# Transformer stack of attention, mixture-of-experts and FP4 feed-forward layers

A Trainium2 kernel in raw Bass, and a series of changes to it. Each change is traced through the code, then its result is given.

The kernel runs as stages separated by `barrier`, and every engine executes its own instruction stream inside a stage. In an attention stage (`w` 0 or 1) the work is cut into units `U = n * NU + u`: the tensor engine forms scores in PSUM banks 0 and 1, the vector engine adds the table `TT[w]` and takes the row extreme, the scalar engine takes the exponential with its row sum, and the vector engine normalises. The tensor engine then transposes the probabilities into banks 2 and 3, the scalar engine copies them out, and `pv` and `y` finish the block, while the pool engine prepares queries, and keys (`w == 0`) or values (`w == 1`), for the next one. Buffers such as `SS`, `PP`, `QP0` and `QP1` are rotated by slot index, and counting semaphores, with values taken from `U`, `n` or `i`, order producers, consumers and reuse. Large scratch areas are carved out of `W1` and `W2`, which also hold the expert weights in other stages.

## The inputs

The reference program's inputs, by name, type and shape:

~~~text
L0_attn_x: float32 [4, 512, 128]
L0_attn_qkv_w: float32 [3072, 128]
L0_attn_out_w: float32 [128, 1024]
L0_attn_bias_p: float32 [16, 1, 1]
L0_attn_bias_a: float32 [16, 1, 1]
L0_attn_rope_freqs: float32 [32]
L0_ffn_gate_w: float32 [32, 128]
L0_ffn_gate_b: float32 [32]
L0_ffn_w1: float32 [32, 129, 512]
L0_ffn_w2: float32 [32, 513, 128]
L1_attn_Wq: float32 [128, 128]
L1_attn_Wk: float32 [128, 128]
L1_attn_Wv: float32 [128, 128]
L1_attn_Wo: float32 [128, 128]
L1_ffn_w_gate: float32 [352, 128]
L1_ffn_w_up: float32 [352, 128]
L1_ffn_w_down: float32 [128, 352]
~~~

## The kernel

This version passes the check below. Parts that the changes do not touch are left out, as marked.

~~~python
import math
from contextlib import ExitStack
import numpy as np
import concourse.bass as bass
from concourse import mybir
F32 = mybir.dt.float32
I32 = mybir.dt.int32
ALU = mybir.AluOpType
ACT = mybir.ActivationFunctionType
AX = mybir.AxisListType
P = 128
B, S, D = 4, 512, 128
NT = B * S // P
TB = S // P
E, H1 = 32, 512
NG, EG = 8, 4
NC1 = H1 // P
LN_EPS = 1e-5
I4, BLK = 352, 16
I4P = 384
GR = 88
BIG = 3.0e38
def at(e, sem, value):
    if isinstance(value, int) and value <= 0:
        return
    e.wait_ge(sem, value)
class Chain:
    def __init__(self, e, sem):
        self.e, self.sem, self.n = e, sem, 0
    def __call__(self, ins):
        ins.then_inc(self.sem, 1)
        self.n += 1
        self.e.wait_ge(self.sem, self.n)
def build(nc, a, out, stop=99):
    ctx = ExitStack()
    with ctx:
        def sb(name, shape, dt=F32):
            return ctx.enter_context(nc.sbuf_tensor(name, shape, dt))
        def sem(name):
            return ctx.enter_context(nc.semaphore(name))
# ... lines 41 to 43 left out
        W1 = sb("W1", [P, E * H1])
        W2 = sb("W2", [P, E * NC1 * D])
        w1_sb = W1[:, :].rearrange("p (e h) -> p e h", e=E)
        w2_sb = W2[:, :].rearrange("p (e c d) -> p e c d", e=E, c=NC1)
        wgu = sb("wgu", [P, 2 * I4])
        wd = sb("wd", [P, 3, D])
        ident = sb("ident", [P, P])
        wo0 = sb("wo0", [P, 8, D])
        wqkv = sb("wqkv", [P, 3, P])
# ... lines 53 to 60 left out
        CT = sb("CT", [P, TB, P])
        oM = sb("oM", [P, B, D])
        scr = sb("scr", [P, 6, 512])
        hsb = scr[:, 0:2, :]
        hT = scr[:, 2:4, :].rearrange("p n (c m) -> p n c m", c=NC1)
        oG = scr[:, 4:6, :].rearrange("p n (g d) -> p (n g) d", d=D)
        mT = sb("mT", [P, E, B])
        o_sb = sb("o_sb", [P, D])
# ... lines 69 to 72 left out
        acol = sb("acol", [P, 16])
        pcol = sb("pcol", [P, 16])
        pa = sb("pa", [P, 4])
        slopes = sb("slopes", [P, 16])
        hmask = sb("hmask", [P, 16])
        st = sb("st", [P, NT, 6])
        mv = sb("mv", [P, NT, 2])
        std = sb("std", [P, NT])
        rstd = sb("rstd", [P, NT])
        col = sb("col", [P, 8])
        top = sb("top", [P, 8])
        eps = sb("eps", [P, 1])
        nmax = sb("nmax", [P, 4])
        sums = sb("sums", [P, 4])
        rsum = sb("rsum", [P, 4])
        PS = ctx.enter_context(nc.psum_tensor("PS", [P, 8, 512], F32))
        def carve(base, start, size):
            return base[:, start:start + size], start + size
        o = 0
        v, o = carve(W2, o, 4096); PT0 = v.rearrange("p (h k q) -> p h k q", h=2, k=4)
        v, o = carve(W2, o, 1792); T0 = v.rearrange("p (h u) -> p h u", h=2)
        v, o = carve(W2, o, 1792); LNB = v.rearrange("p (h u) -> p h u", h=2)
        v, o = carve(W2, o, 2048); AB = v.rearrange("p (n s) -> p n s", n=4)
        v, o = carve(W2, o, 2048); QP0 = v.rearrange("p (r h s) -> p r h s", r=2, h=2)
        v, o = carve(W2, o, 1024); KT0 = v.rearrange("p (r s) -> p r s", r=2)
        v, o = carve(W2, o, 1024); V0 = v.rearrange("p (r k m) -> p r k m", r=2, k=4)
        v, o = carve(W2, o, 1024); SS0 = v.rearrange("p (r s) -> p r s", r=2)
        OT0, o = carve(W2, o, 512)
        assert o <= E * NC1 * D
        PP0 = scr[:, 0:4, :]
        o = 0
        v, o = carve(W1, o, 8192); PT1 = v.rearrange("p (h k q) -> p h k q", h=4, k=4)
        qT1, o = carve(W1, o, 2048)
        kT1, o = carve(W1, o, 2048)
        v, o = carve(W1, o, 2048); V1 = v.rearrange("p (t m) -> p t m", t=NT)
        v, o = carve(W1, o, 2048); T1 = v.rearrange("p (h u) -> p h u", h=4)
        o = 0
        v, o = carve(W2, o, 4096); QP1 = v.rearrange("p (r h s) -> p r h s", r=2, h=4)
        v, o = carve(W2, o, 1024); VS1 = v.rearrange("p (r k j m) -> p r k j m", r=2, k=4, j=4)
        v, o = carve(W2, o, 1024); SS1 = v.rearrange("p (r s) -> p r s", r=2)
        PP1 = scr[:, 0:4, :]
        OT1, o = carve(W2, o, 512)
        D1, o = carve(W2, o, 512)
        v, o = carve(W2, o, 512); wo1 = v.rearrange("p (g d) -> p g d", g=4)
        wq1, o = carve(W2, o, 128)
        wk1, o = carve(W2, o, 128)
        wv1, o = carve(W2, o, 128)
        v, o = carve(W2, o, 1024); q_xs = v.rearrange("p (r n) -> p r n", r=2)
        v, o = carve(W2, o, 1024); q_m = v.rearrange("p (r n) -> p r n", r=2)
        v, o = carve(W2, o, 1024); q_e = v.rearrange("p (r n) -> p r n", r=2)
        v, o = carve(W2, o, 64); q_sc = v.rearrange("p (r n) -> p r n", r=2)
        v, o = carve(W2, o, 64); q_ri = v.rearrange("p (r n) -> p r n", r=2)
        v, o = carve(W2, o, 704); f_sg = v.rearrange("p (r n) -> p r n", r=2)
        v, o = carve(W2, o, 704); f_h = v.rearrange("p (r n) -> p r n", r=2)
        v, o = carve(W2, o, 768); f_hq = v.rearrange("p (r n) -> p r n", r=2)
        v, o = carve(W2, o, 768); f_hT = v.rearrange("p (r c m) -> p r c m", r=2, c=3)
        assert o <= E * NC1 * D
        s_bar = sem("stage_ended")
        s_dve, s_act, s_pool = sem("dve_own"), sem("act_own"), sem("pool_own")
# ... lines 132 to 134 left out
        s_ld1 = sem("attn1_weights_loaded")
        s_con = sem("pool_constants_ready")
        s_ln, s_std, s_xn = sem("variance_ready"), sem("std_ready"), sem("xn_ready")
        s_tp, s_xT = sem("xT_in_psum"), sem("xT_ready")
# ... lines 139 to 146 left out
        s_gu, s_sg, s_hm, s_tph, s_hqT, s_dn, s_fa = (sem("gate_up_in_psum"), sem("silu_ready"), sem("h_ready"), sem("hqT_in_psum"),
                                                      sem("hqT_ready"), sem("down_in_psum"), sem("down_added"))
        s_eps, s_pad, s_qz, s_wo1z, s_d1 = (sem("eps_ready"), sem("pads_zeroed"), sem("q_zeroed"), sem("wo1_zeroed"),
                                            sem("key_minus_query_ready"))
        s_out = sem("out_stored")
        block = ctx.enter_context(nc.Block())
        def barrier(e, k):
            e.drain().then_inc(s_bar, 1)
            e.wait_ge(s_bar, 5 * k)
        def ln_dve(e, ch, l):
            for t in range(NT):
                last = e.bn_stats(st[:, t, :], x[:, t, :])
            ch(last)
            for t in range(NT):
                last = e.bn_aggr(mv[:, t, :], st[:, t, :])
            last.then_inc(s_ln, 1)
            e.wait_ge(s_std, l + 1)
            ch(e.reciprocal(rstd[:, :], std[:, :]))
            for t in range(NT):
                e.tensor_scalar(xn[:, t, :], x[:, t, :], mv[:, t, 0:1], rstd[:, t:t + 1], ALU.subtract, ALU.mult).then_inc(s_xn, 1)
        def ln_act(e, l):
            e.wait_ge(s_ln, l + 1)
            e.activation(std[:, :], mv[:, :, 1], ACT.Sqrt, bias=eps[:, 0:1]).then_inc(s_std, 1)
        def xt_pe(e, l, ready):
            for c in range(B):
                ready(c)
                at(e, s_xT, 4 * l + c - 1)
                for t in range(TB):
                    last = e.transpose(PS[:, c % 2, t * P:(t + 1) * P], xn[:, TB * c + t, :], ident[:, :])
                last.then_inc(s_tp, 1)
        def xt_act(e, l):
            for c in range(B):
                e.wait_ge(s_tp, 4 * l + c + 1)
                e.activation(xT[:, c * S:(c + 1) * S], PS[:, c % 2, :], ACT.Copy).then_inc(s_xT, 1)
        def moe_pe(e, r, l):
# ... lines 182 to 201 left out
            def layer1(g):
                at(e, s_hg, NG * r + g - 1)
                e.wait_ge(s_w[g], (64 if g == 0 else 32) + 16 * r)
                e.matmul(PS[:, g % 2, :], sel1[:, g, :], b1p[:, :], start=True, stop=False, skip_group_check=True)
                for j in range(EG):
                    ex = EG * g + j
                    last = e.matmul(PS[32 * j:32 * j + B, g % 2, :], mT[:, ex, :], w1_sb[:, ex, :],
                                    start=False, stop=True, skip_group_check=True)
                last.then_inc(s_h, 1)
            def hidden_t(g):
                e.wait_ge(s_hg, NG * r + g + 1)
                at(e, s_hT, NG * r + g - 1)
                for c in range(NC1):
                    last = e.transpose(PS[:, 2 + g % 2, c * P:(c + 1) * P], hsb[:, g % 2, c::NC1], ident[:, :])
                last.then_inc(s_htp, 1)
            def layer2(g):
                e.wait_ge(s_hT, NG * r + g + 1)
                at(e, s_oG, NG * r + g - 1)
                e.matmul(PS[:, 4 + g % 2, 0:D], sel1[:, g, :], b2p[:, :], start=True, stop=False, skip_group_check=True)
                for c in range(NC1):
                    for j in range(EG):
                        last = e.matmul(PS[32 * j:32 * j + B, 4 + g % 2, 0:D], hT[:, g % 2, c, 32 * j:32 * j + B],
                                        w2_sb[:, EG * g + j, c, :], start=False, stop=(c == NC1 - 1), skip_group_check=True)
                last.then_inc(s_ops, 1)
# ... lines 226 to 240 left out
        def moe_act(e, r, l):
            ln_act(e, l)
            xt_act(e, l)
            e.wait_ge(s_nm, r + 1)
            e.activation(prob[:, :], prob[:, :], ACT.Exp, bias=col[:, 0:1], accum_out=col[:, 1:2]).then_inc(s_ex, 1)
            e.wait_ge(s_ctp, r + 1)
            e.activation(CT[:, :, :].rearrange("p t m -> p (t m)"), PS[:, 5, :], ACT.Copy).then_inc(s_CT, 1)
            for g in range(NG):
                e.wait_ge(s_h, NG * r + g + 1)
                at(e, s_htp, NG * r + g - 1)
                e.activation(hsb[:, g % 2, :], PS[:, g % 2, :], ACT.Gelu).then_inc(s_hg, 1)
        def moe_dve(e, ch, r, l, after_c=None):
            ln_dve(e, ch, l)
            if r == 0:
# ... lines 255 to 272 left out
            def take_out(g):
                e.wait_ge(s_ops, NG * r + g + 1)
                e.tensor_copy(oG[:, g, :], PS[:, 4 + g % 2, 0:D]).then_inc(s_oG, 1)
# ... lines 276 to 291 left out
        MAGIC = 1.5 * 2.0 ** 22
        def quant_scale(e, ch, src, sc, ri):
            ch(e.tensor_reduce(sc, src, AX.X, ALU.max, apply_absolute_value=True))
            ch(e.tensor_scalar(sc, sc, 1.0 / 6.0, 1e-12, ALU.mult, ALU.max))
            ch(e.reciprocal(ri, sc))
            ch(e.tensor_scalar(ri, ri, 1.0 - 2.0 ** -22, None, ALU.mult))
        def quant_magic(e, ch, src, ri, xs, ex, m):
            ch(e.tensor_tensor(xs, src, ri, ALU.mult))
            ch(e.tensor_scalar(ex, xs.bitcast(I32), 0x7F800000, None, ALU.bitwise_and))
            return e.tensor_scalar(m, ex.bitcast(F32), 1.0, MAGIC, ALU.max, ALU.mult)
        def bc(sc, nb):
            return sc.unsqueeze(2).broadcast_to([sc.shape[0], nb, BLK])
        def blocks(v):
            return v.rearrange("p (n k) -> p n k", k=BLK)
        def quant_weight(e, ch, w, rows, nb):
            sc, ri = q8_sc[0:rows, 0:nb], q8_ri[0:rows, 0:nb]
            n = nb * BLK
            xs, ex, m = q8_xs[0:rows, 0:n], q8_e[0:rows, 0:n], q8_m[0:rows, 0:n]
            quant_scale(e, ch, blocks(w), sc, ri)
            ch(quant_magic(e, ch, blocks(w), bc(ri, nb), blocks(xs), blocks(ex.bitcast(I32)), blocks(m)))
            ch(e.tensor_tensor(xs, xs, m, ALU.add))
            ch(e.tensor_tensor(xs, xs, m, ALU.subtract))
            e.tensor_tensor(blocks(w), blocks(xs), bc(sc, nb), ALU.mult).then_inc(s_wq, 1)
        q8_xs, q8_m = scr[:, 0, :], scr[:, 1, :]
        q8_e = scr[:, 2, :]
# ... lines 317 to 320 left out
        NQ = B + NT
        def q_shape(m):
            return (S, S // BLK) if m < B else (I4, I4 // BLK)
        def q_src(m):
            return xn[:, TB * m:TB * m + TB, :].rearrange("p t d -> p (t d)") if m < B else f_h[:, (m - B) % 2, :]
        def q_dst(m):
            return q_src(m) if m < B else f_hq[:, (m - B) % 2, 0:I4]
        def fp4_pe(e, r, l):
            xt_pe(e, l, lambda c: e.wait_ge(s_q2, NQ * r + c + 1))
            def gate_up(t):
                at(e, s_xT, 4 * l + t // TB + 1)
                at(e, s_hm, NT * r + t - 1)
                lhs = xT[:, t * P:(t + 1) * P]
                e.matmul(PS[:, 2 + 2 * (t % 2), 0:I4], lhs, wgu[:, 0:I4], start=True, stop=True)
                e.matmul(PS[:, 3 + 2 * (t % 2), 0:I4], lhs, wgu[:, I4:], start=True, stop=True).then_inc(s_gu, 1)
            def h_t(t):
                e.wait_ge(s_q2, NQ * r + B + t + 1)
                at(e, s_hqT, NT * r + t)
                for c in range(3):
                    last = e.transpose(PS[:, 6, c * P:(c + 1) * P], f_hq[:, t % 2, c * P:(c + 1) * P], ident[:, :])
                last.then_inc(s_tph, 1)
            def down(t):
                e.wait_ge(s_hqT, NT * r + t + 1)
                if t % TB == 0:
                    at(e, s_fa, B * r + t // TB - 1)
                bank = 7 if (t // TB) % 2 == 0 else 0
                for c in range(3):
                    last = e.matmul(PS[:, bank, (t % TB) * D:(t % TB + 1) * D], f_hT[:, t % 2, c, :], wd[:, c, :],
                                    start=(c == 0), stop=(c == 2), skip_group_check=True)
                last.then_inc(s_dn, 1)
# ... lines 351 to 360 left out
            def h_t(t):
                e.wait_ge(s_tph, NT * r + t + 1)
                at(e, s_dn, NT * r + t - 1)
                e.activation(f_hT[:, t % 2, :, :].rearrange("p c m -> p (c m)"), PS[:, 6, 0:I4P], ACT.Copy).then_inc(s_hqT, 1)
# ... lines 365 to 372 left out
        def fp4_dve(e, ch, r, l):
# ... lines 374 to 377 left out
            def quant(m):
                n, nb = q_shape(m)
                at(e, s_q2, NQ * r + m - 1)
                quant_scale(e, ch, blocks(q_src(m)), q_sc[:, m % 2, 0:nb], q_ri[:, m % 2, 0:nb])
                quant_magic(e, ch, blocks(q_src(m)), bc(q_ri[:, m % 2, 0:nb], nb), blocks(q_xs[:, m % 2, 0:n]),
                            blocks(q_e[:, m % 2, 0:n].bitcast(I32)), blocks(q_m[:, m % 2, 0:n])).then_inc(s_q1, 1)
            def add(q):
                e.wait_ge(s_dn, NT * r + TB * (q + 1))
                xv = x[:, TB * q:TB * q + TB, :].rearrange("p t d -> p (t d)")
                e.scalar_tensor_tensor(xv, PS[:, 7 if q % 2 == 0 else 0, :], 0.5, xv, ALU.mult, ALU.add).then_inc(s_fa, 1)
            for m in range(B):
                quant(m)
            for t in range(NT):
                e.wait_ge(s_sg, NT * r + t + 1)
                e.tensor_tensor(f_h[:, t % 2, :], f_sg[:, t % 2, :], PS[:, 3 + 2 * (t % 2), 0:I4], ALU.mult).then_inc(s_hm, 1)
                e.wait_ge(s_hm, NT * r + t + 1)
                quant(B + t)
# ... lines 395 to 397 left out
        def fp4_pool(e, ch, r):
            for m in range(NQ):
                n, nb = q_shape(m)
                xs, mm = q_xs[:, m % 2, 0:n], q_m[:, m % 2, 0:n]
                e.wait_ge(s_q1, NQ * r + m + 1)
                if m >= B + 2:
                    e.wait_ge(s_tph, NT * r + m - B - 1)
                ch(e.tensor_tensor(xs, xs, mm, ALU.add))
                ch(e.tensor_tensor(xs, xs, mm, ALU.subtract))
                e.tensor_tensor(blocks(q_dst(m)), blocks(xs), bc(q_sc[:, m % 2, 0:nb], nb), ALU.mult).then_inc(s_q2, 1)
        A_SEMS = ("scores_in_psum", "scores_ready", "exp_ready", "recip_ready", "probs_ready", "probsT_in_psum",
                  "probsT_ready", "proj_in_psum", "rope_ready", "qk_ready", "v_ready", "out_in_psum", "outT_ready",
                  "y_in_psum", "y_added", "table_ready", "log_ready", "slopes_picked", "pair_weights_loaded")
        names = {(w, n): sem(f"a{w}_{n}") for w in (0, 1) for n in A_SEMS}
        def att_params(w):
            HB = 2 if w == 0 else 4
            width = (lambda qt: S) if w == 0 else (lambda qt: P * (qt + 1))
            return HB, 4 * HB, width, (8 if w == 0 else 4)
        def g_(w, n):
            return names[(w, n)]
        PT = [PT0, PT1]; SS = [SS0, SS1]; PP = [PP0, PP1]; OT = [OT0, OT1]; TT = [T0, T1]; QP = [QP0, QP1]
        QK = [5, 4]
        TSC = [-0.125, -1.0 / math.sqrt(8.0)]
        wo = [wo0, wo1]
        def att_pe(e, w):
            HB, NU, width, NI = att_params(w)
            def scores(n, b, u):
                U = n * NU + u
                at(e, g_(w, "scores_ready"), U - 1)
                if u == 0:
                    e.wait_ge(g_(w, "qk_ready"), (n + 1) * QK[w])
                h, qt = u // 4, u % 4
                wd_ = width(qt)
                rhs = KT0[:, b % 2, 0:wd_] if w == 0 else kT1[:, b * S:b * S + wd_]
                e.matmul(PS[:, u % 2, 0:wd_], QP[w][:, b % 2, h, qt * P:(qt + 1) * P], rhs,
                         start=True, stop=True).then_inc(g_(w, "scores_in_psum"), 1)
            def proj(n, b, k):
                if k == 0:
                    at(e, g_(w, "v_ready"), n)
                    if b == 0:
                        e.wait_ge(g_(w, "pair_weights_loaded"), n * 4 + 16)
                elif k == 1:
                    at(e, g_(w, "rope_ready"), n * 2)
                else:
                    e.wait_ge(g_(w, "rope_ready"), n * 2 + 1)
                if k < 2:
                    last = e.matmul(PS[:, 4 + k, :], wqkv[:, k, :], xT[:, b * S:(b + 1) * S], start=True, stop=True)
                else:
                    for t in range(TB):
                        last = e.matmul(PS[:, 4, t * P:(t + 1) * P], xT[:, b * S + t * P:b * S + (t + 1) * P],
                                        wqkv[:, 2, :], start=True, stop=True, skip_group_check=True)
                last.then_inc(g_(w, "proj_in_psum"), 1)
            def probs_t(n, u):
                U = n * NU + u
                e.wait_ge(g_(w, "probs_ready"), U + 1)
                at(e, g_(w, "probsT_ready"), U - 1)
                nk = width(u % 4) // P
                for k in range(nk):
                    last = e.transpose(PS[:, 2 + u % 2, k * P:(k + 1) * P], PP[w][:, u % 4, k * P:(k + 1) * P], ident[:, :])
                last.then_inc(g_(w, "probsT_in_psum"), 1)
            def pv(n, b):
                e.wait_ge(g_(w, "probsT_ready"), (n + 1) * NU)
                e.wait_ge(g_(w, "v_ready"), n + 1)
                at(e, g_(w, "outT_ready"), n)
                M = P // HB
                for k in range(4):
                    q0 = 0 if w == 0 else k * P
                    for h in range(HB):
                        lhs = V0[:, b % 2, k, M * h:M * h + M] if w == 0 else VS1[:, b % 2, k, h, :]
                        last = e.matmul(PS[M * h:M * h + M, 6, q0:S], lhs, PT[w][:, h, k, q0:S],
                                        start=(k == 0), stop=(k == 3), skip_group_check=True)
                last.then_inc(g_(w, "out_in_psum"), 1)
            def y(n, i):
                e.wait_ge(g_(w, "outT_ready"), n + 1)
                at(e, g_(w, "y_added"), n)
                for t in range(TB):
                    rhs = wo[w][:, i, :] if isinstance(i, int) else wo[w][:, bass.ds(i, 1), :].rearrange("p a d -> p (a d)")
                    last = e.matmul(PS[:, 7, t * P:(t + 1) * P], OT[w][:, t * P:(t + 1) * P], rhs,
                                    start=True, stop=True, skip_group_check=True)
                last.then_inc(g_(w, "y_in_psum"), 1)
            def body(i):
                for b in range(B):
                    n = i * B + b
                    first = isinstance(i, int) and n == 0
                    last_block = isinstance(i, int) and n == B * NI - 1
                    nb = (b + 1) % B
                    for u in range(NU):
                        if u + 2 < NU:
                            scores(n, b, u + 2)
                        elif not last_block:
                            scores(n + 1, nb, u + 2 - NU)
                        if w == 0 and not last_block and u in (0, 1, 4):
                            proj(n + 1, nb, {0: 0, 1: 1, 4: 2}[u])
                        if u == 2 and not first:
                            pv(n - 1, (b - 1) % B)
                        if u == 4 and not first:
                            y(n - 1, i if b else i - 1)
                        if u:
                            probs_t(n, u - 1)
                        elif not first:
                            probs_t(n - 1, NU - 1)
            if w == 0:
                for k in range(3):
                    proj(0, 0, k)
            else:
                e.wait_ge(s_ld1, 16 * 7)
                for b in range(B):
                    for k, wt in enumerate((wq1, wk1)):
                        at(e, g_(1, "rope_ready"), 2 * (b - 1) + k + 1)
                        e.matmul(PS[:, 4 + k, :], wt, xT[:, b * S:(b + 1) * S], start=True, stop=True)\
                            .then_inc(g_(1, "proj_in_psum"), 1)
                for b in range(B):
                    e.wait_ge(g_(1, "rope_ready"), 2 * B - 1 + b)
                    for t in range(TB):
                        last = e.matmul(PS[:, 4 + b % 2, t * P:(t + 1) * P], xT[:, b * S + t * P:b * S + (t + 1) * P],
                                        wv1, start=True, stop=True, skip_group_check=True)
                    last.then_inc(g_(1, "proj_in_psum"), 1)
            scores(0, 0, 0)
            scores(0, 0, 1)
            body(0)
            with e.Fori(1, NI - 1) as i:
                body(i)
            body(NI - 1)
            probs_t(B * NI - 1, NU - 1)
            pv(B * NI - 1, B - 1)
            y(B * NI - 1, NI - 1)
        def att_act(e, w):
            HB, NU, width, NI = att_params(w)
            def exps(n, u):
                U = n * NU + u
                e.wait_ge(g_(w, "scores_ready"), U + 1)
                at(e, g_(w, "probsT_in_psum"), U - 3)
                wd_ = width(u % 4)
                e.activation(PP[w][:, u % 4, 0:wd_], SS[w][:, u % 2, 0:wd_], ACT.Exp, bias=nmax[:, u % 4:u % 4 + 1],
                             scale=-1.0, accum_out=sums[:, u % 4:u % 4 + 1]).then_inc(g_(w, "exp_ready"), 1)
            def evac(n, u):
                U = n * NU + u
                e.wait_ge(g_(w, "probsT_in_psum"), U + 1)
                if u < 2:
                    at(e, g_(w, "out_in_psum"), n)
                h, qt = u // 4, u % 4
                nk = width(qt) // P
                e.activation(PT[w][:, h, 0:nk, qt * P:(qt + 1) * P],
                             PS[:, 2 + u % 2, 0:nk * P].rearrange("p (k m) -> p k m", k=nk), ACT.Copy)\
                    .then_inc(g_(w, "probsT_ready"), 1)
            def out_t(n):
                e.wait_ge(g_(w, "out_in_psum"), n + 1)
                at(e, g_(w, "y_in_psum"), n)
                e.activation(OT[w], PS[:, 6, :], ACT.Copy).then_inc(g_(w, "outT_ready"), 1)
            def v_copy(n, b):
                at(e, g_(w, "out_in_psum"), n - 1)
                if w == 0:
                    e.wait_ge(g_(w, "proj_in_psum"), n * 3 + 3)
                    e.activation(V0[:, b % 2, :, :].rearrange("p k m -> p (k m)"), PS[:, 4, :], ACT.Copy)\
                        .then_inc(g_(w, "v_ready"), 1)
            def logs(i):
                e.wait_ge(g_(w, "slopes_picked"), i + 1)
                at(e, g_(w, "table_ready"), i)
                for h in range(2):
                    e.activation(LNB[:, h, :], dist[:, :], ACT.Ln, bias=1.0, scale=pa[:, h:h + 1]).then_inc(g_(w, "log_ready"), 1)
            def body(i):
                for b in range(B):
                    n = i * B + b
                    first = isinstance(i, int) and n == 0
                    last_block = isinstance(i, int) and n == B * NI - 1
                    for u in range(NU):
                        exps(n, u)
                        if u == 2 and not first:
                            out_t(n - 1)
                        if u >= 2:
                            evac(n, u - 2)
                        elif not first:
                            evac(n - 1, NU + u - 2)
                        if w == 0 and u == 5 and not last_block:
                            v_copy(n + 1, (b + 1) % B)
                        if w == 0 and b == 1 and u == 4 and not (isinstance(i, int) and i == NI - 1):
                            logs(i + 1)
            if w == 0:
                logs(0)
                v_copy(0, 0)
            else:
                for b in range(B):
                    for k, dst in enumerate((qT1, kT1)):
                        e.wait_ge(g_(1, "proj_in_psum"), 2 * b + k + 1)
                        e.activation(dst[:, b * S:(b + 1) * S], PS[:, 4 + k, :], ACT.Copy).then_inc(g_(1, "rope_ready"), 1)
# ... lines 583 to 585 left out
                        .then_inc(g_(1, "rope_ready"), 1)
            body(0)
            with e.Fori(1, NI - 1) as i:
                body(i)
            body(NI - 1)
            n = B * NI - 1
            evac(n, NU - 2)
            evac(n, NU - 1)
            out_t(n)
        def att_dve(e, ch, w):
            HB, NU, width, NI = att_params(w)
            def add_max(n, u):
                h, qt = u // 4, u % 4
                wd_ = width(qt)
                u0 = 384 - P * qt
                e.tensor_tensor_reduce(SS[w][:, u % 2, 0:wd_], PS[:, u % 2, 0:wd_], TT[w][:, h, u0:u0 + wd_],
                                       scale=TSC[w], scalar=BIG, op0=ALU.add, op1=ALU.min,
                                       accum_out=nmax[:, u % 4:u % 4 + 1]).then_inc(g_(w, "scores_ready"), 1)
            def step(n, u, first):
                U = n * NU + u
                e.wait_ge(g_(w, "scores_in_psum"), U + 1)
                if not (first and u < 2):
                    e.wait_ge(g_(w, "exp_ready"), U - 1)
                    norm(n, u - 2) if u >= 2 else norm(n - 1, NU + u - 2)
                add_max(n, u)
            def norm(n, u):
                U = n * NU + u
                e.reciprocal(rsum[:, u % 4:u % 4 + 1], sums[:, u % 4:u % 4 + 1]).then_inc(g_(w, "recip_ready"), 1)
                e.wait_ge(g_(w, "recip_ready"), U + 1)
                wd_ = width(u % 4)
                e.tensor_scalar(PP[w][:, u % 4, 0:wd_], PP[w][:, u % 4, 0:wd_], rsum[:, u % 4:u % 4 + 1], None, ALU.mult)\
                    .then_inc(g_(w, "probs_ready"), 1)
            def rope(n, k):
                e.wait_ge(g_(w, "proj_in_psum"), n * 3 + k + 1)
                at(e, g_(w, "qk_ready"), n * 5)
                e.tensor_tensor(AB[:, 2 * k, :], PS[:, 4 + k, :], cosT[:, :], ALU.mult)
                e.tensor_tensor(AB[0:64, 2 * k + 1, :], PS[64:128, 4 + k, :], sinT[64:128, :], ALU.mult)
                e.tensor_tensor(AB[64:128, 2 * k + 1, :], PS[0:64, 4 + k, :], sinT[0:64, :], ALU.mult)\
                    .then_inc(g_(w, "rope_ready"), 1)
            def add_y(n, b):
                e.wait_ge(g_(w, "y_in_psum"), n + 1)
                at(e, g_(w, "y_added"), n)
                xv = x[:, TB * b:TB * b + TB, :].rearrange("p t d -> p (t d)")
                e.tensor_tensor(xv, PS[:, 7, :], xv, ALU.add).then_inc(g_(w, "y_added"), 1)
            def pick(i):
                if w == 1:
                    at(e, g_(w, "qk_ready"), i * (4 * B))
                    j = 4 * i
                    e.tensor_copy(pa[:, 0:4], hmask[:, bass.ds(j, 4)]).then_inc(g_(w, "slopes_picked"), 1)
                    return
                j = 2 * i
                e.tensor_copy(pa[:, 0:2], acol[:, bass.ds(j, 2)])
                e.tensor_copy(pa[:, 2:4], pcol[:, bass.ds(j, 2)]).then_inc(g_(w, "slopes_picked"), 1)
            def table(i):
                at(e, g_(w, "scores_ready"), i * (B * NU))
                if w == 0:
                    e.wait_ge(g_(w, "log_ready"), 2 * i + 2)
                    e.wait_ge(g_(w, "slopes_picked"), i + 1)
                    e.tensor_scalar(T0[:, 0, :], LNB[:, 0, :], pa[:, 2:3], None, ALU.mult)
                    e.tensor_scalar(T0[:, 1, :], LNB[:, 1, :], pa[:, 3:4], None, ALU.mult).then_inc(g_(w, "table_ready"), 1)
                else:
                    for h in range(4):
                        j = 4 * i + h
                        last = e.tensor_scalar(T1[:, h, :], D1, slopes[:, bass.ds(j, 1)], math.sqrt(8.0), ALU.mult, ALU.mult)
                    last.then_inc(g_(w, "table_ready"), 1)
                e.wait_ge(g_(w, "table_ready"), i + 1)
            pick_at = 1 if w == 0 else 3
            def body(i):
                for b in range(B):
                    n = i * B + b
                    first = isinstance(i, int) and n == 0
                    last_block = isinstance(i, int) and n == B * NI - 1
                    for u in range(NU):
                        if b == 0 and u == 0:
                            table(i)
                        step(n, u, first)
                        if w == 0 and u in (1, 2) and not last_block:
                            rope(n + 1, u - 1)
                        if u == 5 and not first:
                            add_y(n - 1, (b - 1) % B)
                        if b == pick_at and u == 3 and not (isinstance(i, int) and i == NI - 1):
                            pick(i + 1)
            pick(0)
            if w == 0:
                e.memset(QP0, 0.0).then_inc(s_qz, 1)
                rope(0, 0)
                rope(0, 1)
            body(0)
            with e.Fori(1, NI - 1) as i:
                body(i)
            body(NI - 1)
            n = B * NI - 1
            for u in (NU - 2, NU - 1):
                e.wait_ge(g_(w, "exp_ready"), n * NU + u + 1)
                norm(n, u)
            add_y(n, B - 1)
        def att_pool(e, ch, w):
            HB, NU, width, NI = att_params(w)
            def qk(n, i, b):
                at(e, g_(w, "scores_in_psum"), (n - 1) * NU)
                at(e, g_(w, "qk_ready"), n * QK[w])
                if w == 0:
                    e.wait_ge(g_(w, "rope_ready"), n * 2 + 1)
                    for h in range(2):
                        for p0 in (32 * h, 64 + 32 * h):
                            e.tensor_tensor(QP0[p0:p0 + 32, b % 2, h, :], AB[p0:p0 + 32, 0, :], AB[p0:p0 + 32, 1, :], ALU.add)\
                                .then_inc(g_(w, "qk_ready"), 1)
                    e.wait_ge(g_(w, "rope_ready"), n * 2 + 2)
                    e.wait_ge(g_(w, "qk_ready"), n * 5 + 4)
                    e.tensor_tensor(KT0[:, b % 2, :], AB[:, 2, :], AB[:, 3, :], ALU.add).then_inc(g_(w, "qk_ready"), 1)
                else:
                    for h in range(4):
                        if h == 0:
                            e.wait_ge(g_(w, "slopes_picked"), i + 1)
                        e.tensor_tensor(QP1[:, b % 2, h, :], qT1[:, b * S:(b + 1) * S],
                                        pa[:, h:h + 1].broadcast_to([P, S]), ALU.mult)\
                            .then_inc(g_(w, "qk_ready"), 1)
                    at(e, g_(w, "out_in_psum"), n - 1)
                    j = 32 * i
                    e.tensor_copy(VS1[:, b % 2, :, :, 0:8],
                                  V1[:, TB * b:TB * b + TB, bass.ds(j, 32)].rearrange("p k (j d) -> p k j d", j=4))\
                        .then_inc(g_(w, "v_ready"), 1)
            def body(i):
                for b in range(B):
                    if isinstance(i, int) and i == NI - 1 and b == B - 1:
                        continue
                    qk(i * B + b + 1, i if b < B - 1 else i + 1, (b + 1) % B)
            if w == 0:
                e.wait_ge(s_qz, 1)
            else:
                ch(e.memset(VS1, 0.0))
                e.wait_ge(g_(1, "rope_ready"), 3 * B)
            qk(0, 0, 0)
            body(0)
            with e.Fori(1, NI - 1) as i:
                body(i)
            body(NI - 1)
        def consts_pool(e, ch):
            ch(e.memset(ident[:, :], 0.0))
            e.affine_select(out=ident[:, :], in_=ident[:, :], compare_op=ALU.not_equal, fill=1.0, base=0,
                            pattern=[[-1, P]], channel_multiplier=1).then_inc(s_con, 1)
            e.wait_ge(s_con, 1)
            ch(e.memset(sel1[:, :, :], 0.0))
            e.tensor_copy(sel1[0:E, :, :].rearrange("p g (j b) -> p (g j) b", b=32),
                          ident[0:E, 0:E].unsqueeze(2).broadcast_to([E, E, 32])).then_inc(s_con, 1)
            ch(e.memset(selg[:, :, :], 0.0))
            src = ident[:, :].rearrange("p (j b) -> p b j", b=32)[:, 0:B, :]
            for g in range(NG):
                last = e.tensor_copy(selg[:, g, :].rearrange("p (b e) -> p b e", b=B)[:, :, EG * g:EG * g + EG], src)
            last.then_inc(s_con, 1)
            ch(e.iota(cosT[:, :], [[1, S]], base=0, channel_multiplier=0, allow_small_or_imprecise_dtypes=True))
            e.iota(dist[:, :], [[1, 896]], base=-384, channel_multiplier=-1, allow_small_or_imprecise_dtypes=True).then_inc(s_con, 1)
            ch(e.memset(hmask[:, :], 1.0))
            ch(e.affine_select(out=hmask[:, :], in_=hmask[:, :], compare_op=ALU.is_ge, fill=0.0, base=0,
                               pattern=[[-8, 16]], channel_multiplier=1))
            ch(e.affine_select(out=hmask[:, :], in_=hmask[:, :], compare_op=ALU.is_ge, fill=0.0, base=7,
                               pattern=[[8, 16]], channel_multiplier=-1))
        TWO_PI = 2.0 * math.pi
# ... lines 744 to 746 left out
        RND = 1.5 * 2.0 ** 23
        def prep_dve(e, ch):
            e.wait_ge(s_con, 4)
            e.wait_ge(s_ldc, 16 * 8)
            ang, k, r = scr[:, 0, :], scr[:, 1, :], scr[:, 2, :]
# ... lines 752 to 777 left out
        def prep_act(e):
            e.wait_ge(s_con, 4)
            e.activation(dist[:, :], dist[:, :], ACT.Abs)
            e.wait_ge(s_trig, 1)
            e.activation(cosT[:, :], scr[:, 0, :], ACT.Sin).then_inc(s_trg, 1)
            e.activation(sinT[:, :], scr[:, 2, :], ACT.Sin).then_inc(s_trg, 1)
        def prep_pe(e):
            for half in range(2):
# ... lines 786 to 797 left out
        def _(sp):
# ... lines 799 to 813 left out
            def w2_load(g):
                e0, e1 = EG * g, EG * g + EG
                sp.dma_start(w2_sb[:, e0:e1, :, :].rearrange("p e c d -> p e (c d)"),
                             a["w2"][e0:e1, 0:H1, :].rearrange("e (p c) d -> p e (c d)", p=P)).then_inc(s_w[g], 16)
# ... lines 818 to 824 left out
            with sp.Fori(1, 8) as i:
                sp.wait_ge(pj, i * 12)
                sp.dma_start(wqkv[:, :, :], a["wqkv"][bass.ds(i, 1), :, :].rearrange("a p (k m) -> (a p) k m", k=3)).then_inc(pw, 16)
            barrier(sp, 2)
            for g in range(NG):
# ... lines 830 to 843 left out
        def _(pool):
# ... lines 845 to 855 left out
            pool.affine_select(out=D1, in_=D1, compare_op=ALU.is_ge, fill=-1e30, base=384,
                               pattern=[[-1, S]], channel_multiplier=1).then_inc(s_d1, 1)
            att_pool(pool, ch, 1)
            barrier(pool, 5)
            fp4_pool(pool, ch, 1)
            barrier(pool, 6)
        def moe_act_first(act):
            ln_act(act, 0)
            xt_act(act, 0)
            act.wait_ge(s_nm, 1)
            act.activation(prob[:, :], prob[:, :], ACT.Exp, bias=col[:, 0:1], accum_out=col[:, 1:2]).then_inc(s_ex, 1)
            act.wait_ge(s_ctp, 1)
            act.activation(CT[:, :, :].rearrange("p t m -> p (t m)"), PS[:, 5, :], ACT.Copy).then_inc(s_CT, 1)
# ... lines 869 to 894 left out
        def _(pe):
            pe.wait_ge(s_con, 1)
            moe_pe(pe, 0, 0, )
            barrier(pe, 1)
# ... lines 899 to 913 left out
        def _(dve):
# ... lines 915 to 920 left out
            def prep():
                dve.wait_ge(s_ldf, 32)
                prep_dve(dve, ch)
# ... lines 924 to 932 left out
            ln_dve(dve, ch, 4)
            dve.wait_ge(s_d1, 1)
            att_dve(dve, ch, 1)
            barrier(dve, 5)
            fp4_dve(dve, ch, 1, 5)
            barrier(dve, 6)
_OUT = (B, S, D)
def kernel(**inputs):
# ... lines 941 to 962 left out
    aps = {k[3:]: nc.dram_tensor(k, a.shape, _mybir.dt.from_np(a.dtype), kind="ExternalInput").ap() for k, a in arrays.items()}
    out = nc.dram_tensor("out", _OUT, _mybir.dt.from_np(_np.dtype("float32")), kind="ExternalOutput").ap()
# ... lines 965 to 968 left out
~~~

## The check

Each version is built for the chip and then run in the instruction-level simulator with its race detector on. The run must end, and the outputs must be finite and agree with the reference within bounds. A version can fail by a data race (a PSUM bank conflict among them), a semaphore race, a deadlock, NaN or inf, wrong values, a read of memory that it has not written, or a refusal by the build. The simulator fills memory that was never written with NaN and refuses most reads of bytes that still belong to an earlier tile.

## Change 1, to the kernel above

~~~diff
--- before.py
+++ after.py
@@ -110,7 +110,7 @@
         v, o = carve(W2, o, 4096); QP1 = v.rearrange("p (r h s) -> p r h s", r=2, h=4)
         v, o = carve(W2, o, 1024); VS1 = v.rearrange("p (r k j m) -> p r k j m", r=2, k=4, j=4)
         v, o = carve(W2, o, 1024); SS1 = v.rearrange("p (r s) -> p r s", r=2)
-        PP1 = scr[:, 0:4, :]
+        v, o = carve(W2, o, 1024); PP1 = v.rearrange("p (r s) -> p r s", r=2)
         OT1, o = carve(W2, o, 512)
         D1, o = carve(W2, o, 512)
         v, o = carve(W2, o, 512); wo1 = v.rearrange("p (g d) -> p g d", g=4)
@@ -453,7 +453,7 @@
                 at(e, g_(w, "probsT_ready"), U - 1)
                 nk = width(u % 4) // P
                 for k in range(nk):
-                    last = e.transpose(PS[:, 2 + u % 2, k * P:(k + 1) * P], PP[w][:, u % 4, k * P:(k + 1) * P], ident[:, :])
+                    last = e.transpose(PS[:, 2 + u % 2, k * P:(k + 1) * P], PP[w][:, u % 2, k * P:(k + 1) * P], ident[:, :])
                 last.then_inc(g_(w, "probsT_in_psum"), 1)
             def pv(n, b):
                 e.wait_ge(g_(w, "probsT_ready"), (n + 1) * NU)
@@ -526,10 +526,10 @@
             def exps(n, u):
                 U = n * NU + u
                 e.wait_ge(g_(w, "scores_ready"), U + 1)
-                at(e, g_(w, "probsT_in_psum"), U - 3)
+                at(e, g_(w, "probsT_in_psum"), U - 1)
                 wd_ = width(u % 4)
-                e.activation(PP[w][:, u % 4, 0:wd_], SS[w][:, u % 2, 0:wd_], ACT.Exp, bias=nmax[:, u % 4:u % 4 + 1],
-                             scale=-1.0, accum_out=sums[:, u % 4:u % 4 + 1]).then_inc(g_(w, "exp_ready"), 1)
+                e.activation(PP[w][:, u % 2, 0:wd_], SS[w][:, u % 2, 0:wd_], ACT.Exp, bias=nmax[:, u % 2:u % 2 + 1],
+                             scale=-1.0, accum_out=sums[:, u % 2:u % 2 + 1]).then_inc(g_(w, "exp_ready"), 1)
             def evac(n, u):
                 U = n * NU + u
                 e.wait_ge(g_(w, "probsT_in_psum"), U + 1)
@@ -595,25 +595,23 @@
         def att_dve(e, ch, w):
             HB, NU, width, NI = att_params(w)
             def add_max(n, u):
+                U = n * NU + u
+                e.wait_ge(g_(w, "scores_in_psum"), U + 1)
+                at(e, g_(w, "exp_ready"), U - 1)
                 h, qt = u // 4, u % 4
                 wd_ = width(qt)
                 u0 = 384 - P * qt
+                e.wait_ge(*((s_con, 4) if w == 0 else (s_d1, 1)))
                 e.tensor_tensor_reduce(SS[w][:, u % 2, 0:wd_], PS[:, u % 2, 0:wd_], TT[w][:, h, u0:u0 + wd_],
                                        scale=TSC[w], scalar=BIG, op0=ALU.add, op1=ALU.min,
-                                       accum_out=nmax[:, u % 4:u % 4 + 1]).then_inc(g_(w, "scores_ready"), 1)
-            def step(n, u, first):
-                U = n * NU + u
-                e.wait_ge(g_(w, "scores_in_psum"), U + 1)
-                if not (first and u < 2):
-                    e.wait_ge(g_(w, "exp_ready"), U - 1)
-                    norm(n, u - 2) if u >= 2 else norm(n - 1, NU + u - 2)
-                add_max(n, u)
+                                       accum_out=nmax[:, u % 2:u % 2 + 1]).then_inc(g_(w, "scores_ready"), 1)
             def norm(n, u):
                 U = n * NU + u
-                e.reciprocal(rsum[:, u % 4:u % 4 + 1], sums[:, u % 4:u % 4 + 1]).then_inc(g_(w, "recip_ready"), 1)
+                e.wait_ge(g_(w, "exp_ready"), U + 1)
+                e.reciprocal(rsum[:, u % 2:u % 2 + 1], sums[:, u % 2:u % 2 + 1]).then_inc(g_(w, "recip_ready"), 1)
                 e.wait_ge(g_(w, "recip_ready"), U + 1)
                 wd_ = width(u % 4)
-                e.tensor_scalar(PP[w][:, u % 4, 0:wd_], PP[w][:, u % 4, 0:wd_], rsum[:, u % 4:u % 4 + 1], None, ALU.mult)\
+                e.tensor_scalar(PP[w][:, u % 2, 0:wd_], PP[w][:, u % 2, 0:wd_], rsum[:, u % 2:u % 2 + 1], None, ALU.mult)\
                     .then_inc(g_(w, "probs_ready"), 1)
             def rope(n, k):
                 e.wait_ge(g_(w, "proj_in_psum"), n * 3 + k + 1)
@@ -637,7 +635,6 @@
                 e.tensor_copy(pa[:, 0:2], acol[:, bass.ds(j, 2)])
                 e.tensor_copy(pa[:, 2:4], pcol[:, bass.ds(j, 2)]).then_inc(g_(w, "slopes_picked"), 1)
             def table(i):
-                at(e, g_(w, "scores_ready"), i * (B * NU))
                 if w == 0:
                     e.wait_ge(g_(w, "log_ready"), 2 * i + 2)
                     e.wait_ge(g_(w, "slopes_picked"), i + 1)
@@ -658,10 +655,14 @@
                     for u in range(NU):
                         if b == 0 and u == 0:
                             table(i)
-                        step(n, u, first)
+                        add_max(n, u)
+                        if u:
+                            norm(n, u - 1)
+                        elif not first:
+                            norm(n - 1, NU - 1)
                         if w == 0 and u in (1, 2) and not last_block:
                             rope(n + 1, u - 1)
-                        if u == 5 and not first:
+                        if u == 4 and not first:
                             add_y(n - 1, (b - 1) % B)
                         if b == pick_at and u == 3 and not (isinstance(i, int) and i == NI - 1):
                             pick(i + 1)
@@ -675,9 +676,7 @@
                 body(i)
             body(NI - 1)
             n = B * NI - 1
-            for u in (NU - 2, NU - 1):
-                e.wait_ge(g_(w, "exp_ready"), n * NU + u + 1)
-                norm(n, u)
+            norm(n, NU - 1)
             add_y(n, B - 1)
         def att_pool(e, ch, w):
             HB, NU, width, NI = att_params(w)
~~~

The change cuts `PP`, `nmax`, `sums` and `rsum` to two slots in use, moves `PP1` into `W2`, normalises one unit behind, and drops the `scores_ready` wait in `table`. Two things are to be checked: whether `exps` reuses a slot only after `norm` and `probs_t` finish with it, and whether `table` rewrites `TT[w]` only after the last `add_max` has read it.

`exps` of unit U waits for `probsT_in_psum` U - 1, so `probs_t` of unit U - 2, the previous user of slot `u % 2`, has finished. That transpose waited for `probs_ready` U - 1, so `norm` of U - 2 had read `sums` and `rsum` and written `PP`. `add_max` rewrites `SS` and `nmax` after `exp_ready` U - 1, which means `exps` of U - 2 is done. The waits look backward: `probs_t` of U - 2 runs in tensor step U - 1 and needs a `norm` issued after `add_max` of U - 1, whose scores were issued in step U - 3. With `PP1`, the `w == 1` carves end at 15232 of 16384 columns.

For `table`, let L be the last unit of the previous `i`. Step `u = NU - 1` issues `add_max` of L and then `norm` of L - 1, whose reciprocal must finish before `e.wait_ge(g_(w, "recip_ready"), U + 1)` passes. The Trainium skill's page "PSUM — Partial Sum Buffer" states that VectorE's queue is strict FIFO, so a finished reciprocal means a finished `add_max` of L. `table` comes after that wait, so `TT[w]` has been read.

Verdict: it passes the check.

Result: the version passed the check.

## Change 2, on top of change 1

~~~diff
--- before.py
+++ after.py
@@ -82,9 +82,9 @@
         col = sb("col", [P, 8])
         top = sb("top", [P, 8])
         eps = sb("eps", [P, 1])
-        nmax = sb("nmax", [P, 4])
-        sums = sb("sums", [P, 4])
-        rsum = sb("rsum", [P, 4])
+        nmax = sb("nmax", [P, 2])
+        sums = sb("sums", [P, 2])
+        rsum = sb("rsum", [P, 2])
         PS = ctx.enter_context(nc.psum_tensor("PS", [P, 8, 512], F32))
         def carve(base, start, size):
             return base[:, start:start + size], start + size
@@ -97,9 +97,8 @@
         v, o = carve(W2, o, 1024); KT0 = v.rearrange("p (r s) -> p r s", r=2)
         v, o = carve(W2, o, 1024); V0 = v.rearrange("p (r k m) -> p r k m", r=2, k=4)
         v, o = carve(W2, o, 1024); SS0 = v.rearrange("p (r s) -> p r s", r=2)
+        v, o = carve(W2, o, 1024); PP0 = v.rearrange("p (r s) -> p r s", r=2)
         OT0, o = carve(W2, o, 512)
-        assert o <= E * NC1 * D
-        PP0 = scr[:, 0:4, :]
         o = 0
         v, o = carve(W1, o, 8192); PT1 = v.rearrange("p (h k q) -> p h k q", h=4, k=4)
         qT1, o = carve(W1, o, 2048)
@@ -488,14 +487,11 @@
                             scores(n + 1, nb, u + 2 - NU)
                         if w == 0 and not last_block and u in (0, 1, 4):
                             proj(n + 1, nb, {0: 0, 1: 1, 4: 2}[u])
-                        if u == 2 and not first:
+                        if u == 1 and not first:
                             pv(n - 1, (b - 1) % B)
-                        if u == 4 and not first:
+                        if u == 3 and not first:
                             y(n - 1, i if b else i - 1)
-                        if u:
-                            probs_t(n, u - 1)
-                        elif not first:
-                            probs_t(n - 1, NU - 1)
+                        probs_t(n, u)
             if w == 0:
                 for k in range(3):
                     proj(0, 0, k)
@@ -518,7 +514,6 @@
             with e.Fori(1, NI - 1) as i:
                 body(i)
             body(NI - 1)
-            probs_t(B * NI - 1, NU - 1)
             pv(B * NI - 1, B - 1)
             y(B * NI - 1, NI - 1)
         def att_act(e, w):
@@ -601,7 +596,6 @@
                 h, qt = u // 4, u % 4
                 wd_ = width(qt)
                 u0 = 384 - P * qt
-                e.wait_ge(*((s_con, 4) if w == 0 else (s_d1, 1)))
                 e.tensor_tensor_reduce(SS[w][:, u % 2, 0:wd_], PS[:, u % 2, 0:wd_], TT[w][:, h, u0:u0 + wd_],
                                        scale=TSC[w], scalar=BIG, op0=ALU.add, op1=ALU.min,
                                        accum_out=nmax[:, u % 2:u % 2 + 1]).then_inc(g_(w, "scores_ready"), 1)
@@ -626,11 +620,6 @@
                 xv = x[:, TB * b:TB * b + TB, :].rearrange("p t d -> p (t d)")
                 e.tensor_tensor(xv, PS[:, 7, :], xv, ALU.add).then_inc(g_(w, "y_added"), 1)
             def pick(i):
-                if w == 1:
-                    at(e, g_(w, "qk_ready"), i * (4 * B))
-                    j = 4 * i
-                    e.tensor_copy(pa[:, 0:4], hmask[:, bass.ds(j, 4)]).then_inc(g_(w, "slopes_picked"), 1)
-                    return
                 j = 2 * i
                 e.tensor_copy(pa[:, 0:2], acol[:, bass.ds(j, 2)])
                 e.tensor_copy(pa[:, 2:4], pcol[:, bass.ds(j, 2)]).then_inc(g_(w, "slopes_picked"), 1)
@@ -646,7 +635,6 @@
                         last = e.tensor_scalar(T1[:, h, :], D1, slopes[:, bass.ds(j, 1)], math.sqrt(8.0), ALU.mult, ALU.mult)
                     last.then_inc(g_(w, "table_ready"), 1)
                 e.wait_ge(g_(w, "table_ready"), i + 1)
-            pick_at = 1 if w == 0 else 3
             def body(i):
                 for b in range(B):
                     n = i * B + b
@@ -664,11 +652,11 @@
                             rope(n + 1, u - 1)
                         if u == 4 and not first:
                             add_y(n - 1, (b - 1) % B)
-                        if b == pick_at and u == 3 and not (isinstance(i, int) and i == NI - 1):
+                        if w == 0 and b == 1 and u == 3 and not (isinstance(i, int) and i == NI - 1):
                             pick(i + 1)
-            pick(0)
             if w == 0:
                 e.memset(QP0, 0.0).then_inc(s_qz, 1)
+                pick(0)
                 rope(0, 0)
                 rope(0, 1)
             body(0)
@@ -682,7 +670,6 @@
             HB, NU, width, NI = att_params(w)
             def qk(n, i, b):
                 at(e, g_(w, "scores_in_psum"), (n - 1) * NU)
-                at(e, g_(w, "qk_ready"), n * QK[w])
                 if w == 0:
                     e.wait_ge(g_(w, "rope_ready"), n * 2 + 1)
                     for h in range(2):
@@ -690,14 +677,11 @@
                             e.tensor_tensor(QP0[p0:p0 + 32, b % 2, h, :], AB[p0:p0 + 32, 0, :], AB[p0:p0 + 32, 1, :], ALU.add)\
                                 .then_inc(g_(w, "qk_ready"), 1)
                     e.wait_ge(g_(w, "rope_ready"), n * 2 + 2)
-                    e.wait_ge(g_(w, "qk_ready"), n * 5 + 4)
                     e.tensor_tensor(KT0[:, b % 2, :], AB[:, 2, :], AB[:, 3, :], ALU.add).then_inc(g_(w, "qk_ready"), 1)
                 else:
                     for h in range(4):
-                        if h == 0:
-                            e.wait_ge(g_(w, "slopes_picked"), i + 1)
-                        e.tensor_tensor(QP1[:, b % 2, h, :], qT1[:, b * S:(b + 1) * S],
-                                        pa[:, h:h + 1].broadcast_to([P, S]), ALU.mult)\
+                        j = 4 * i + h
+                        e.tensor_scalar(QP1[:, b % 2, h, :], qT1[:, b * S:(b + 1) * S], hmask[:, bass.ds(j, 1)], None, ALU.mult)\
                             .then_inc(g_(w, "qk_ready"), 1)
                     at(e, g_(w, "out_in_psum"), n - 1)
                     j = 32 * i
~~~

The change moves `PP0` into `W2`, runs `probs_t`, `pv` and `y` one step earlier, reads `hmask` directly in `qk`, and drops both `qk_ready` waits there. Two things are to be checked: whether `PP0` and `OT0` fit in `W2` clear of live data, and whether `qk_ready` increments for `QP0` and `KT0` stay ordered without the pool engine waiting on its own count.

The `w == 0` carves reach 14848 columns after `SS0`; `PP0` takes 1024 and `OT0` 512, which ends at 16384, exactly `E * NC1 * D`. Each carve starts where the last ended, so the first place holds.

In `qk` the four `QP0` adds cover 32 partitions each, at `p0` 0, 64, 32 and 96, and the `KT0` add covers 128. Between blocks an order survives: `rope(n, 0)` waits for `qk_ready` 5n before it raises `rope_ready` to 2n + 1. Inside a block, only `rope_ready` 2n + 2 stands before the `KT0` add. The vector engine's `rope(n, 1)` raises it, and it says nothing about the pool adds of the same block.

The Trainium skill's "GPSIMD Engine Reference" states that each Q7 core starts the next instruction once its own share is finished. It gives core k partitions 16k to 16k + 15 of every instruction; counted from the first partition of the add at `p0 = 32`, core 0 reads `AB` on partitions 32 to 47. In the `KT0` add those partitions belong to core 2, which has no share in the `QP0` adds and may start without waiting for them. Two cores then read the same 16 partitions unordered, a race although the columns differ.

Verdict: it fails with a data race.

Result: the version failed with a data race.

~~~text
RaceCondition: Serialization hazard (Pool instruction with Q7 core 0 reading SBUF partitions 32-47 then Pool instruction with Q7 core 2 reading SBUF partitions 32-47): the earlier instruction is Pool instruction #27 and engine Pool is only synchronized with Pool instructions through #24 when the current instruction issues; two Q7 cores both reading, or both writing, the same 16 SBUF partitions at the same time can corrupt data and hang the Pool engine (seen on trn2 hardware). Make the Pool engine wait for the earlier instruction's completion before it issues the current one.
Earlier instruction:
I-170 :  PL TensorTensor out=[dt.float32@W2_set+534528:[[16384, 32], [1, 512]]] in=[dt.float32@W2_set+531968:[[16384, 32], [1, 512]], dt.float32@W2_set+532480:[[16384, 32], [1, 512]]] op=AluOpType.add  update:S[a0_qk_ready]++1
Current instruction:
[cut]
~~~

## Change 3, on top of change 1

~~~diff
--- before.py
+++ after.py
@@ -82,9 +82,9 @@
         col = sb("col", [P, 8])
         top = sb("top", [P, 8])
         eps = sb("eps", [P, 1])
-        nmax = sb("nmax", [P, 4])
-        sums = sb("sums", [P, 4])
-        rsum = sb("rsum", [P, 4])
+        nmax = sb("nmax", [P, 2])
+        sums = sb("sums", [P, 2])
+        rsum = sb("rsum", [P, 2])
         PS = ctx.enter_context(nc.psum_tensor("PS", [P, 8, 512], F32))
         def carve(base, start, size):
             return base[:, start:start + size], start + size
@@ -97,9 +97,8 @@
         v, o = carve(W2, o, 1024); KT0 = v.rearrange("p (r s) -> p r s", r=2)
         v, o = carve(W2, o, 1024); V0 = v.rearrange("p (r k m) -> p r k m", r=2, k=4)
         v, o = carve(W2, o, 1024); SS0 = v.rearrange("p (r s) -> p r s", r=2)
+        v, o = carve(W2, o, 1024); PP0 = v.rearrange("p (r s) -> p r s", r=2)
         OT0, o = carve(W2, o, 512)
-        assert o <= E * NC1 * D
-        PP0 = scr[:, 0:4, :]
         o = 0
         v, o = carve(W1, o, 8192); PT1 = v.rearrange("p (h k q) -> p h k q", h=4, k=4)
         qT1, o = carve(W1, o, 2048)
@@ -488,14 +487,11 @@
                             scores(n + 1, nb, u + 2 - NU)
                         if w == 0 and not last_block and u in (0, 1, 4):
                             proj(n + 1, nb, {0: 0, 1: 1, 4: 2}[u])
-                        if u == 2 and not first:
+                        if u == 1 and not first:
                             pv(n - 1, (b - 1) % B)
-                        if u == 4 and not first:
+                        if u == 3 and not first:
                             y(n - 1, i if b else i - 1)
-                        if u:
-                            probs_t(n, u - 1)
-                        elif not first:
-                            probs_t(n - 1, NU - 1)
+                        probs_t(n, u)
             if w == 0:
                 for k in range(3):
                     proj(0, 0, k)
@@ -518,7 +514,6 @@
             with e.Fori(1, NI - 1) as i:
                 body(i)
             body(NI - 1)
-            probs_t(B * NI - 1, NU - 1)
             pv(B * NI - 1, B - 1)
             y(B * NI - 1, NI - 1)
         def att_act(e, w):
@@ -601,7 +596,6 @@
                 h, qt = u // 4, u % 4
                 wd_ = width(qt)
                 u0 = 384 - P * qt
-                e.wait_ge(*((s_con, 4) if w == 0 else (s_d1, 1)))
                 e.tensor_tensor_reduce(SS[w][:, u % 2, 0:wd_], PS[:, u % 2, 0:wd_], TT[w][:, h, u0:u0 + wd_],
                                        scale=TSC[w], scalar=BIG, op0=ALU.add, op1=ALU.min,
                                        accum_out=nmax[:, u % 2:u % 2 + 1]).then_inc(g_(w, "scores_ready"), 1)
@@ -626,11 +620,6 @@
                 xv = x[:, TB * b:TB * b + TB, :].rearrange("p t d -> p (t d)")
                 e.tensor_tensor(xv, PS[:, 7, :], xv, ALU.add).then_inc(g_(w, "y_added"), 1)
             def pick(i):
-                if w == 1:
-                    at(e, g_(w, "qk_ready"), i * (4 * B))
-                    j = 4 * i
-                    e.tensor_copy(pa[:, 0:4], hmask[:, bass.ds(j, 4)]).then_inc(g_(w, "slopes_picked"), 1)
-                    return
                 j = 2 * i
                 e.tensor_copy(pa[:, 0:2], acol[:, bass.ds(j, 2)])
                 e.tensor_copy(pa[:, 2:4], pcol[:, bass.ds(j, 2)]).then_inc(g_(w, "slopes_picked"), 1)
@@ -646,7 +635,6 @@
                         last = e.tensor_scalar(T1[:, h, :], D1, slopes[:, bass.ds(j, 1)], math.sqrt(8.0), ALU.mult, ALU.mult)
                     last.then_inc(g_(w, "table_ready"), 1)
                 e.wait_ge(g_(w, "table_ready"), i + 1)
-            pick_at = 1 if w == 0 else 3
             def body(i):
                 for b in range(B):
                     n = i * B + b
@@ -664,11 +652,11 @@
                             rope(n + 1, u - 1)
                         if u == 4 and not first:
                             add_y(n - 1, (b - 1) % B)
-                        if b == pick_at and u == 3 and not (isinstance(i, int) and i == NI - 1):
+                        if w == 0 and b == 1 and u == 3 and not (isinstance(i, int) and i == NI - 1):
                             pick(i + 1)
-            pick(0)
             if w == 0:
                 e.memset(QP0, 0.0).then_inc(s_qz, 1)
+                pick(0)
                 rope(0, 0)
                 rope(0, 1)
             body(0)
@@ -682,7 +670,6 @@
             HB, NU, width, NI = att_params(w)
             def qk(n, i, b):
                 at(e, g_(w, "scores_in_psum"), (n - 1) * NU)
-                at(e, g_(w, "qk_ready"), n * QK[w])
                 if w == 0:
                     e.wait_ge(g_(w, "rope_ready"), n * 2 + 1)
                     for h in range(2):
@@ -694,10 +681,8 @@
                     e.tensor_tensor(KT0[:, b % 2, :], AB[:, 2, :], AB[:, 3, :], ALU.add).then_inc(g_(w, "qk_ready"), 1)
                 else:
                     for h in range(4):
-                        if h == 0:
-                            e.wait_ge(g_(w, "slopes_picked"), i + 1)
-                        e.tensor_tensor(QP1[:, b % 2, h, :], qT1[:, b * S:(b + 1) * S],
-                                        pa[:, h:h + 1].broadcast_to([P, S]), ALU.mult)\
+                        j = 4 * i + h
+                        e.tensor_scalar(QP1[:, b % 2, h, :], qT1[:, b * S:(b + 1) * S], hmask[:, bass.ds(j, 1)], None, ALU.mult)\
                             .then_inc(g_(w, "qk_ready"), 1)
                     at(e, g_(w, "out_in_psum"), n - 1)
                     j = 32 * i
~~~

The change moves `PP0` into `W2`, runs `probs_t`, `pv` and `y` one step earlier, reads `hmask` directly in `qk`, and drops its `n * QK[w]` wait on `qk_ready`. Two things are to be checked: whether each `qk_ready` count still identifies finished `qk` writes, and whether `probs_t(n, u)` in its own step waits only on work the other engines can reach.

For `w == 0` each `qk` makes five increments, and the wait for `n * 5 + 4` still separates the `QP0` adds from `KT0`. The `QP0` adds of block n wait for `rope_ready` 2n + 1, and `rope(n, 0)` waits for `qk_ready` 5n, so blocks cannot mix their counts. For `w == 1` the four `QP1` operations span 128 partitions; the Trainium skill's "GPSIMD Engine Reference" has each core take its own partitions in turn, so completions keep program order and 4(n + 1) means block n is written. `scores_in_psum` `(n - 1) * NU` frees slot `b % 2`.

`probs_t` of U needs `norm` of U and `evac` of U - 2. That `norm` follows `add_max` of U + 1, whose scores left in tensor step U - 1, and `exps` of U needs `add_max` of U and `probs_t` of U - 2. `pv(n - 1)` at `u == 1` needs `evac(n - 1, NU - 1)`, issued after `exps(n, 1)`, which needs the previous block's transposes. `y` at `u == 3` needs `out_t`, issued after `exps(n, 2)`, which needs `probs_t(n, 0)`. These waits point backward, and `OT0` ends at column 16384 of 16384.

Verdict: it passes the check.

Result: the version passed the check.

## Change 4, on top of change 3

~~~diff
--- before.py
+++ after.py
@@ -596,6 +596,7 @@
                 h, qt = u // 4, u % 4
                 wd_ = width(qt)
                 u0 = 384 - P * qt
+                e.wait_ge(*((s_con, 4) if w == 0 else (s_d1, 1)))
                 e.tensor_tensor_reduce(SS[w][:, u % 2, 0:wd_], PS[:, u % 2, 0:wd_], TT[w][:, h, u0:u0 + wd_],
                                        scale=TSC[w], scalar=BIG, op0=ALU.add, op1=ALU.min,
                                        accum_out=nmax[:, u % 2:u % 2 + 1]).then_inc(g_(w, "scores_ready"), 1)
@@ -620,6 +621,11 @@
                 xv = x[:, TB * b:TB * b + TB, :].rearrange("p t d -> p (t d)")
                 e.tensor_tensor(xv, PS[:, 7, :], xv, ALU.add).then_inc(g_(w, "y_added"), 1)
             def pick(i):
+                if w == 1:
+                    at(e, g_(w, "qk_ready"), i * (4 * B))
+                    j = 4 * i
+                    e.tensor_copy(pa[:, 0:4], hmask[:, bass.ds(j, 4)]).then_inc(g_(w, "slopes_picked"), 1)
+                    return
                 j = 2 * i
                 e.tensor_copy(pa[:, 0:2], acol[:, bass.ds(j, 2)])
                 e.tensor_copy(pa[:, 2:4], pcol[:, bass.ds(j, 2)]).then_inc(g_(w, "slopes_picked"), 1)
@@ -635,6 +641,7 @@
                         last = e.tensor_scalar(T1[:, h, :], D1, slopes[:, bass.ds(j, 1)], math.sqrt(8.0), ALU.mult, ALU.mult)
                     last.then_inc(g_(w, "table_ready"), 1)
                 e.wait_ge(g_(w, "table_ready"), i + 1)
+            pick_at = 1 if w == 0 else 3
             def body(i):
                 for b in range(B):
                     n = i * B + b
@@ -652,11 +659,11 @@
                             rope(n + 1, u - 1)
                         if u == 4 and not first:
                             add_y(n - 1, (b - 1) % B)
-                        if w == 0 and b == 1 and u == 3 and not (isinstance(i, int) and i == NI - 1):
+                        if b == pick_at and u == 3 and not (isinstance(i, int) and i == NI - 1):
                             pick(i + 1)
+            pick(0)
             if w == 0:
                 e.memset(QP0, 0.0).then_inc(s_qz, 1)
-                pick(0)
                 rope(0, 0)
                 rope(0, 1)
             body(0)
@@ -670,6 +677,7 @@
             HB, NU, width, NI = att_params(w)
             def qk(n, i, b):
                 at(e, g_(w, "scores_in_psum"), (n - 1) * NU)
+                at(e, g_(w, "qk_ready"), n * QK[w])
                 if w == 0:
                     e.wait_ge(g_(w, "rope_ready"), n * 2 + 1)
                     for h in range(2):
@@ -681,8 +689,10 @@
                     e.tensor_tensor(KT0[:, b % 2, :], AB[:, 2, :], AB[:, 3, :], ALU.add).then_inc(g_(w, "qk_ready"), 1)
                 else:
                     for h in range(4):
-                        j = 4 * i + h
-                        e.tensor_scalar(QP1[:, b % 2, h, :], qT1[:, b * S:(b + 1) * S], hmask[:, bass.ds(j, 1)], None, ALU.mult)\
+                        if h == 0:
+                            e.wait_ge(g_(w, "slopes_picked"), i + 1)
+                        e.tensor_tensor(QP1[:, b % 2, h, :], qT1[:, b * S:(b + 1) * S],
+                                        pa[:, h:h + 1].broadcast_to([P, S]), ALU.mult)\
                             .then_inc(g_(w, "qk_ready"), 1)
                     at(e, g_(w, "out_in_psum"), n - 1)
                     j = 32 * i
~~~

The change restores copying `hmask` columns into `pa` through `pick` for `w == 1`, with `qk` reading `pa`, and restores the `n * QK[w]` wait and the constants wait in `add_max`. Two things are to be checked: whether `pick` overwrites `pa` only after every `qk` of the previous `i` has read it, and whether the `slopes_picked` and `qk_ready` waits can never form a cycle.

For `w == 1` each `qk` makes four increments, 16 per `i`. `pick(i + 1)` waits for `qk_ready` 16(i + 1), the completions of blocks 0 to 4i + 3, which include all the readers of the current `pa`. The next reader, `qk` of block 4i + 4, first waits for `slopes_picked` i + 2, which is the increment of `pick(i + 1)`, so it cannot supply a count early. For `w == 0`, `pick(i + 1)` follows `table(i)`, which waited for `log_ready` 2i + 2 and `table_ready` i + 1, so both readers of `pa` are done.

`pick(i + 1)` stands at `b == 3`, `u == 3`, after `add_max` in block n = 4i + 3. The scores it used came after the tensor engine waited for `qk_ready` 4(n + 1) = 16(i + 1), so the wait is already met. The tensor engine needs the next `qk` only at `u = 14` of that block, and the vector engine passes `u == 3` without it. Besides `slopes_picked`, the `QP1` writes of that `qk` ask for scores through block 4i + 2 and for the pool engine's own earlier counts. `s_con` 4 and `s_d1` 1 are reached before the respective loops, so no circle exists.

Verdict: it passes the check.

Result: the version passed the check.
